# A change to a kernel

A Trainium2 kernel in raw Bass. Each change is traced through the code before it is run; then its result is given, and at the end why.

## The inputs

From the reference program:

~~~python
kernel_name = 'mk_seq_preln_d2_jaxref_r8_9f8cfd'
~~~

The reference program's inputs, by name, type and shape:

~~~text
L0_attn_x: float32 [4, 512, 256]
L0_attn_q_kernel: float32 [16, 256, 128]
L0_attn_kv_kernel: float32 [2, 8, 256, 128]
L0_attn_out_kernel: float32 [16, 128, 256]
L0_attn_q_norm_scale: float32 [128]
L0_attn_k_norm_scale: float32 [128]
L0_ffn_gate_w: float32 [16, 256]
L0_ffn_w1: float32 [16, 352, 256]
L0_ffn_w2: float32 [16, 256, 176]
L0_ffn_shared_w1: float32 [704, 256]
L0_ffn_shared_w2: float32 [256, 352]
L1_attn_Wq: float32 [256, 256]
L1_attn_Wk: float32 [256, 256]
L1_attn_Wv: float32 [256, 256]
L1_attn_Wo: float32 [256, 256]
L1_attn_bo: float32 [256]
L1_ffn_w1: float32 [1024, 256]
L1_ffn_b1: float32 [1024]
L1_ffn_w2: float32 [256, 1024]
L1_ffn_b2: float32 [256]
~~~

## The kernel

This version passes the check below. Parts that the changes do not touch are left out, as marked.

~~~python
from contextlib import ExitStack
import concourse.bass as bass
from concourse import mybir
F32 = mybir.dt.float32
F32R = mybir.dt.float32r
BF16 = mybir.dt.bfloat16
ALU = mybir.AluOpType
ACT = mybir.ActivationFunctionType
AX = mybir.AxisListType
I32 = mybir.dt.int32
P = 128
BATCHES, SEQ, D = 4, 512, 256
TT = SEQ // P
KT = D // P
NTILES = BATCHES * TT
LN_EPS = 1e-5
HEADS0, KV0, HD0 = 16, 8, 128
RMS_EPS = 1e-6
ATTN_SCALE0 = 0.08838834764831845
GROUPS = KV0
STEPS = GROUPS * TT
OLDER_STEPS = STEPS - GROUPS
K_RING, V_RING, PROB_RING, PART_RING = 2 * GROUPS, 4 * GROUPS, 4, 4
LAST_LAG = 10
FILL_STEPS = 2 * GROUPS
CHUNKS, STAGES = GROUPS + 4, 3
EXPERTS, INTER, TOP_K, SHARED = 16, 176, 6, 352
FEATS = EXPERTS * INTER + SHARED
FT = -(-FEATS // P)
ROUTE, ROUTED = 18, 17
SHARED_TILES = SHARED // P
WEIGHTED = FT - SHARED_TILES
C_RING = 3
SG_RING = 3
PIECE = 32
HEADS1, HD1 = 16, 16
PAIRS = HEADS1 // 2
HEADS_T = P // HD1
PAIRS_T = HEADS_T // 2
VW = 32
MAX_ROW = 48
STACK_RING = 4
COPIES = ((0, 0, 1), (0, 1, 0))
STACK_ROWS, HEAD_ROWS = 3 * HD1, 64
STACKED = 2 * 16
KEPT_COPIES = 2 * 3 * 16
S1_RING = 3
SCALE1 = 0.25
RAW_USES, FIRST_USES, LAST_USES = 8, 4, 6
DFF = 1024
HT = DFF // P
H_RING = 3
QUANT_EPS = 1e-8
WABS_PARTS, TERN_PARTS, SIGN_PARTS = 4, 4, 2
def build(nc, dram, out):
    with ExitStack() as ctx:
        def sem(name):
            return ctx.enter_context(nc.semaphore(name))
        def sb(name, shape, dt=F32, where=None):
            return (where or ctx).enter_context(nc.sbuf_tensor(name, shape, dt))
        ps = ctx.enter_context(nc.psum_tensor("ps", [P, 8, 512], F32))
# ... lines 62 to 89 left out
        nmax = sb("nmax", [P, 2, 2], where=part_a)
        psums = sb("psums", [P, 2, 2], where=part_a)
        rsums = sb("rsums", [P, 2, 2], where=part_a)
        prob = yT[:].rearrange("p a (b h f) -> p (a b) h f", b=2, h=2)
        probT = sb("probT", [P, 2, 2, P], where=part_a)
        parted = sb("parted", [P, PART_RING, 2, 2, P], where=part_a)
        enc = [sb(f"enc_{part}", [P, 2, 2 * P], F32R, part_a) for part in ("hi", "lo")]
        rope1 = sb("rope1", [P, 2, 3 * P], where=part_a)
        rope2 = sb("rope2", [P, 2, 3 * P], where=part_a)
        qkn = sb("qkn", [P, 2, 3 * P], where=part_a)
        cos_in, sin_in = (yT[:, i, :].rearrange("p (t f) -> p t f", t=TT) for i in range(2))
        sq = rope2
        stage = x_res[:, TT:NTILES, :].rearrange("p (s a) d -> p s (a d)", s=STAGES)
        part_a.close()
        part_b = ExitStack()
        w1moe = [sb(f"w1moe_{part}", [P, FT, KT, 2, P], F32R, part_b) for part in ("hi", "lo")]
        w2moe = [sb(f"w2moe_{part}", [P, FT, D], F32R, part_b) for part in ("hi", "lo")]
        gate = sb("gate", [P, KT, 2, EXPERTS], F32R, part_b)
        w2_in = sb("w2_in", [P, 2, D], where=part_b)
        w1_in = yT[:].rearrange("p s (c h f) -> p s c h f", c=KT, h=2)
        c_rows = sb("c_rows", [P, C_RING, SEQ], where=part_b)
        sb("gap_b0", [P, 64], where=part_b)
        lg = sb("lg", [P, TT, EXPERTS], where=part_b)
        gmax = sb("gmax", [P, TT], where=part_b)
        gate_in = lg[:, 0:KT, :]
        gsum = sb("gsum", [P, TT], where=part_b)
        ginv = sb("ginv", [P, TT], where=part_b)
        gprob = sb("gprob", [P, TT, EXPERTS + 2], where=part_b)
        gtop = sb("gtop", [P, TT, 8], where=part_b)
        gmark = sb("gmark", [P, TT, EXPERTS + 2], where=part_b)
        gexp = gmark[:, :, 0:EXPERTS]
        gmask = lg
        comb = sb("comb", [P, TT, PIECE], where=part_b)
        cT = xn[0:PIECE, 0:2, :].rearrange("p a d -> p (a d)")
        sb("gap_b1", [P, 256], where=part_b)
        sg = sb("sg", [P, SG_RING, SEQ], where=part_b)
        moe_act = [sb(f"moe_act_{part}", [P, 2, SEQ], F32R, part_b) for part in ("hi", "lo")]
        part_b.close()
        part_c = ExitStack()
        wqk1 = [sb(f"wqk1_{part}", [P, KT, 2 * D], F32R, part_c) for part in ("hi", "lo")]
        wqk1_in = sb("wqk1_in", [P, KT * 2 * D], where=part_c)
        wv1 = [sb(f"wv1_{part}", [P, KT, D], F32R, part_c) for part in ("hi", "lo")]
        wv1_in = sb("wv1_in", [P, KT * D], where=part_c)
        wo1 = sb("wo1", [P, KT, D], where=part_c)
        bo1 = sb("bo1", [P, D], where=part_c)
        b1m = sb("b1m", [P, HT], where=part_c)
        wabs = sb("wabs", [P, 2 * WABS_PARTS], where=part_c)
        wsum = sb("wsum", [P, 2], where=part_c)
        wscl = sb("wscl", [P, 2], where=part_c)
        whalf = sb("whalf", [P, 2], where=part_c)
        wmhalf = sb("wmhalf", [P, 2], where=part_c)
        xnT1 = [sb(f"xnT1_{part}", [P, KT, SEQ], F32R, part_c) for part in ("hi", "lo")]
        wm1 = sb("wm1", [P, KT, DFF], where=part_c)
        wm2 = sb("wm2", [P, HT, D], where=part_c)
        oT1 = sb("oT1", [P, 2, SEQ], where=part_c)
        oinv = sb("oinv", [P, 2, TT, 4], where=part_c)
        ones = sb("ones", [P, P], where=part_c)
        sb("gap_c1", [P, 48], where=part_c)
        qk1 = [sb(f"qk1_{part}", [P, 2, 2, SEQ], F32R, part_c) for part in ("hi", "lo")]
        qst = sb("qst", [P, STACK_RING, SEQ], F32R, part_c)
        kst = sb("kst", [P, STACK_RING, SEQ], F32R, part_c)
        v1 = sb("v1", [P, TT, HEADS1 * VW], where=part_c)
        nm1 = sb("nm1", [P, 2, TT, P], where=part_c)
        qsm = sb("qsm", [P, 2, SEQ], F32R, part_c)
        raw = sb("raw", [P, 2, SEQ], where=part_c)
        otok = sb("otok", [P, TT, D], where=part_c)
        oTn = sb("oTn", [P, KT, SEQ], where=part_c)
        pT1 = sb("pT1", [P, 2, 4, TT, SEQ], where=part_c)
        b2r = sb("b2r", [P, D], where=part_c)
        part_c.close()
        part_d = ExitStack()
        wneg = sb("wneg", [P, 2, KT * DFF], where=part_d)
        part_d.close()
        hact = sb("hact", [P, H_RING, SEQ], where=part_d)
        hact2 = [sb(f"hact_{part}", [P, H_RING, SEQ], F32R, part_d) for part in ("hi", "lo")]
        sb("gap_d", [P, 8192], where=part_d)
        wt1 = sb("wt1", [P, KT, DFF], F32R, part_d)
        wt2 = sb("wt2", [P, HT, D], F32R, part_d)
        part_d.close()
        x_loaded = [sem(f"x_loaded{i}") for i in range(3)]
        consts_loaded = sem("consts_loaded")
        tables_loaded = sem("tables_loaded")
        chunk_loaded = [sem(f"chunk_loaded{i}") for i in range(STAGES)]
        gate_loaded = sem("gate_loaded")
        comb_kept = sem("comb_kept")
        c_loaded = [sem(f"c_loaded{i}") for i in range(C_RING)]
        moe_loaded = [sem(f"moe_loaded{i}") for i in range(2)]
        moe_high, moe_split = sem("moe_high"), sem("moe_split")
        gate_high, gate_split = sem("gate_high"), sem("gate_split")
# ... lines 179 to 193 left out
        projected, squared, v0_kept = sem("projected"), sem("squared"), sem("v0_kept")
# ... lines 195 to 200 left out
        prob_turned, probT_ready, probT_parted = sem("prob_turned"), sem("probT_ready"), sem("probT_parted")
        attended, enc_high, enc_split = sem("attended"), sem("enc_high"), sem("enc_split")
        heads_used, out0_added = sem("heads_used"), sem("out0_added")
# ... lines 204 to 215 left out
        bias_added, bias2_added = sem("bias_added"), sem("bias2_added")
# ... lines 217 to 226 left out
        block = ctx.enter_context(nc.Block())
        def wait(eng, s, value):
            if not (isinstance(value, int) and value <= 0):
                eng.wait_ge(s, value)
        def alone(m):
            return m % STEPS < GROUPS
        def with_older(m):
            return m // STEPS * OLDER_STEPS + max(m % STEPS - GROUPS + 1, 0)
# ... lines 235 to 237 left out
        def slot_age(j):
            age = 1
            while sg_slot(j - age) != sg_slot(j):
                age += 1
            return age
        def owners(m):
            owner = [EXPERTS if f < SHARED else min((f - SHARED) // INTER, EXPERTS - 1) for f in range(m * P, m * P + P)]
            starts = [f for f in range(P) if f == 0 or owner[f] != owner[f - 1]]
            return [(owner[f], f, end) for f, end in zip(starts, starts[1:] + [P])]
        c_slot = lambda m: (m - SHARED_TILES) % C_RING
        def c_count(m):
            return 16 * sum(len(owners(i)) for i in range(SHARED_TILES, m + 1) if c_slot(i) == c_slot(m))
        C_COUNTS = [max(c_count(m) for m in range(SHARED_TILES, FT) if c_slot(m) == s) for s in range(C_RING)]
        def c_last(b, m):
            before = [i for i in range(SHARED_TILES, FT) if c_slot(i) == c_slot(m)]
            at = before.index(m)
            return b * WEIGHTED + before[at - 1] - SHARED_TILES + 1 if at else (b - 1) * WEIGHTED + before[-1] - SHARED_TILES + 1
        def s1_slot(p):
            return 1 if p % (2 * TT * PAIRS) == 2 * TT * PAIRS - 1 else p % (2 * TT * PAIRS) % S1_RING
        def s1_age(p):
            age = 1
            while s1_slot(p - age) != s1_slot(p):
                age += 1
            return age
        def raw_before(b):
            if isinstance(b, int) and b in (0, BATCHES):
                return -2 if b == 0 else FIRST_USES + RAW_USES * (BATCHES - 2) + LAST_USES
            return b * RAW_USES - (RAW_USES - FIRST_USES)
        MLP_LATER = {(2, 1): 3, (2, 4): 4, (2, 6): 5, (3, 0): 6, (3, 2): 7, (3, 7): 8}
        MLP_AFTER = {(0, 3): 0, (0, 7): 1, (1, 6): 2, **MLP_LATER}
        GELU_AFTER = {(1, 4): 0, (1, 5): 1, (1, 7): 2, **MLP_LATER}
        TAIL1 = 4
        SCALES_AT = (4, 5)
        SUM_AT = {(n, i): 2 * n + i // 4 for n in range(4) for i in (2, 6)}
        TERN_AT = {(5 + q // 3, 1 + 2 * (q % 3)): q for q in range(2 * TERN_PARTS)}
# ... lines 273 to 276 left out
        def _(sp):
            sp.dma_start(ident[:], dram["c_ident"]).then_inc(consts_loaded, 16)
            sp.dma_start(x_res[:, 0, :], dram["x"][0, 0:P]).then_inc(x_loaded[0], 16)
            def load_chunk(j):
                if j >= STAGES + GROUPS:
                    sp.wait_ge(wo_split, j - STAGES - GROUPS + 1)
                elif j >= STAGES:
                    sp.wait_ge(wqkv_split, j - STAGES + 1)
                src = dram["wqkv"][:, j] if j < GROUPS else dram["wo0"][:, 4 * (j - GROUPS):4 * (j - GROUPS) + 4, :]
                sp.dma_start(stage[:, j % STAGES, :], src.rearrange("p c f -> p (c f)")).then_inc(chunk_loaded[j % STAGES], 16)
            load_chunk(0)
            load_chunk(1)
            sp.dma_start(qks[:, 0:2, :], dram["qs"].unsqueeze(0).unsqueeze(0).to_broadcast((P, 2, P))
                         ).then_inc(tables_loaded, 16)
            sp.dma_start(qks[:, 2, :], dram["ks"].unsqueeze(0).to_broadcast((P, P))).then_inc(tables_loaded, 16)
            sp.dma_start(cos_in, dram["c_cos"]).then_inc(tables_loaded, 16)
            sp.dma_start(sin_in, dram["c_sin"]).then_inc(tables_loaded, 16)
            sp.dma_start(older[:], dram["c_older"]).then_inc(older_loaded, 16)
            for j in range(2, STAGES):
                load_chunk(j)
            sp.dma_start(x_res[:, 1:TT, :], dram["x"][0, P:SEQ].rearrange("(t p) d -> p t d", p=P)).then_inc(x_loaded[1], 16)
            for j in range(STAGES, CHUNKS):
                load_chunk(j)
            sp.wait_ge(wo_split, CHUNKS - GROUPS)
            sp.dma_start(x_res[:, TT:NTILES, :], dram["x"][1:BATCHES].rearrange("b (t p) d -> p (b t) d", p=P)
                         ).then_inc(x_loaded[2], 16)
            for which in range(2):
                sp.dma_start(copies[:, which, :, STACK_ROWS:HEAD_ROWS, :],
                             dram["c_rows"][which].unsqueeze(0).unsqueeze(0).to_broadcast(
                                 (2, HEADS_T, HEAD_ROWS - STACK_ROWS, SEQ))).then_inc(rows_kept, 16)
            wait(sp, out0_added, BATCHES * TT)
            sp.dma_start(gate_in, dram["gate"]).then_inc(gate_loaded, 16)
            def keep_comb(b):
                sp.wait_ge(route_step, b * ROUTE + (3 + ROUTE))
                sp.dma_start(comb_rows[b], cT[0:EXPERTS + 1, :]).then_inc(comb_kept, 16)
                sp.wait_ge(comb_kept, 16 * (b + 1))
            def spread_rows(b, m):
                if b >= 1 or m >= SHARED_TILES + C_RING:
                    sp.wait_ge(weighted, c_last(b, m))
                for row, first, end in owners(m):
                    sp.dma_start(c_rows[first:end, c_slot(m), :],
                                 comb_rows[b, row].unsqueeze(0).to_broadcast((end - first, SEQ))
                                 ).then_inc(c_loaded[c_slot(m)], 16)
            def keep_copies(b, tile):
                if b >= 1:
                    for s in range(STACK_RING):
                        sp.wait_ge(stacked[s], STACKED * (2 * (b - 1) + tile + 1))
                for which in range(2):
                    if b == 0:
                        sp.wait_ge(qk1_split, 2 * tile + which + 1)
                    else:
                        sp.wait_ge(raw_used, (raw_before(b) if tile else raw_before(b - 1) + 4) + which + 1)
                    for copy, part in enumerate(COPIES[which]):
                        sp.dma_start(copies[tile, which, :, copy * HD1:(copy + 1) * HD1, :],
                                     qk1[part][:, tile, which, :].bitcast(F32)).then_inc(copies_kept[tile], 16)
            def stack_pair(b, n):
                k = b * PAIRS + n
                if n % PAIRS_T == 0:
                    sp.wait_ge(copies_kept[n // PAIRS_T], KEPT_COPIES * (b + 1))
                if k >= STACK_RING:
                    sp.wait_ge(st_ready, (k - STACK_RING + 1) * 2 * TT)
                for which, dst in enumerate((qst, kst)):
                    h = n % PAIRS_T * 2
                    sp.dma_start(dst[:, n % STACK_RING, :].bitcast(F32),
                                 copies[n // PAIRS_T, which, h:h + 2].rearrange("h r f -> (h r) f")
                                 ).then_inc(stacked[n % STACK_RING], 16)
            for j in range(FT + 4):
                if j < FT:
                    if j >= 2:
                        sp.wait_ge(moe_split, j - 1)
                    sp.dma_start(w1_in[:, j % 2], dram["w1moe"][:, j]).then_inc(moe_loaded[j % 2], 16)
                    sp.dma_start(w2_in[:, j % 2, :], dram["w2moe"][:, j]).then_inc(moe_loaded[j % 2], 16)
                if j == SHARED_TILES + 4:
                    keep_comb(0)
                if j >= SHARED_TILES + 4:
                    spread_rows(0, j - 4)
            for b in range(1, BATCHES):
                keep_comb(b)
                for m in range(SHARED_TILES, FT):
                    if b == BATCHES - 1 and m == 12:
                        sp.wait_ge(gu_ready, b * FT + 11)
                        sp.dma_start(wqk1_in[:], dram["wqk1"]).then_inc(wqk1_loaded, 16)
                        sp.dma_start(wv1_in[:], dram["wv1"]).then_inc(wv1_loaded, 16)
                        sp.dma_start(wo1[:], dram["wo1"]).then_inc(c_rest_loaded, 16)
                        sp.dma_start(bo1[:], dram["bo1"].unsqueeze(0).to_broadcast((P, D))).then_inc(c_rest_loaded, 16)
                    spread_rows(b, m)
                    if b == BATCHES - 1:
                        if m == 21:
                            sp.wait_ge(rows_kept, 2 * 16)
                            keep_copies(0, 0)
                        if m == 22:
                            stack_pair(0, 0)
                            stack_pair(0, 1)
                        if m == 23:
                            keep_copies(0, 1)
            for b in range(BATCHES):
                if b >= 1:
                    keep_copies(b, 0)
                for n in range(2 if b == 0 else 0, PAIRS):
                    if b >= 1 and n == PAIRS_T:
                        keep_copies(b, 1)
                    stack_pair(b, n)
            sp.dma_start(b2r[:], dram["b2"].unsqueeze(0).to_broadcast((P, D))).then_inc(b2_loaded, 16)
            for b in range(BATCHES):
                for half in range(2):
                    t = 2 * half
                    sp.wait_ge(y_added, (BATCHES + b) * TT + t + 2)
                    sp.dma_start(out[b, t * P:(t + 2) * P].rearrange("(t p) d -> p t d", p=P),
                                 x_res[:, b * TT + t:b * TT + t + 2, :]).then_inc(out_stored, 16)
            sp.wait_ge(out_stored, 16 * 2 * BATCHES)
        @block.gpsimd
        def _(pool):
            nc.gpsimd.memset(minus_half[:], -0.5).then_inc(half_set, 1)
            nc.gpsimd.memset(eps_sum[:], HD0 * RMS_EPS).then_inc(half_set, 1)
            pool.dma_start(ident_b[:], dram["c_ident"]).then_inc(masks_loaded, 16)
            pool.dma_start(causal[:], dram["c_causal"]).then_inc(masks_loaded, 16)
            pool.wait_ge(half_set, 2)
            def rstd(i):
                pool.wait_ge(ln_var, i + 1)
                nc.gpsimd.tensor_tensor(ln_rs[:], ln_ve[:], minus_half[:, 0:TT], ALU.pow).then_inc(ln_rstd, 1)
            def tile_rms(b, t):
                pool.wait_ge(tile_var, b * TT + t + 1)
                nc.gpsimd.tensor_tensor(ln_rs[:, t % TT:t % TT + 1], ln_ve[:, t % TT:t % TT + 1], minus_half[:, 0:1], ALU.pow
                                        ).then_inc(tile_rstd, 1)
            def split_wo(j):
                pool.wait_ge(chunk_high, j + 1)
                c = 4 * (j - GROUPS)
                nc.gpsimd.tensor_tensor(wo[1][:, c:c + 4, :].rearrange("p h f -> p (h f)"), stage[:, j % STAGES, :],
                                        wo[0][:, c:c + 4, :].rearrange("p h f -> p (h f)"), ALU.subtract).then_inc(wo_split, 1)
            def part_probT(b, n, new, old):
                m = n - 7
# ... lines 408 to 431 left out
            def tables(t):
                h2 = HD0 // 2
                three = lambda table, half: table[:, t:t + 1, half].to_broadcast((P, 3, half.stop - half.start))
                nc.gpsimd.tensor_tensor(cos3[:, t], three(cos_in, slice(0, HD0)), qks[:], ALU.mult).then_inc(tables_ready, 1)
                nc.gpsimd.tensor_tensor(sin3[:, t, :, 0:h2], three(sin_in, slice(0, h2)), qks[:, :, h2:HD0], ALU.mult
                                        ).then_inc(tables_ready, 1)
                nc.gpsimd.tensor_tensor(sin3[:, t, :, h2:HD0], three(sin_in, slice(h2, HD0)), qks[:, :, 0:h2], ALU.mult
                                        ).then_inc(tables_ready, 1)
# ... lines 440 to 454 left out
            for n in range(LAST_LAG):
                part_probT(BATCHES, n, False, True)
            pool.wait_ge(out0_added, BATCHES * TT)
            for i in range(1, BATCHES + 1):
                rstd(i)
            def add_bias(b):
                xs = x_res[:, b * TT:(b + 1) * TT, :]
                nc.gpsimd.tensor_tensor(xs, xs, bo1[:].unsqueeze(1).to_broadcast((P, TT, D)), ALU.add
                                        ).then_inc(bias_added, 1)
            pool.wait_ge(gu_ready, (BATCHES - 1) * FT + 21)
            nc.gpsimd.memset(v1[:], 0.0).then_inc(c_consts_ready, 1)
# ... lines 466 to 474 left out
            def norm_apply(i, b):
                pool.wait_ge(xn_turned, i * KT + 1)
                pool.wait_ge(ln_rstd, i + 1)
                for t in range(TT):
                    nc.gpsimd.tensor_scalar(xn[:, t, :], x_res[:, b * TT + t, :], bn_mv[:, t, 0:1], ln_rs[:, t:t + 1],
                                            ALU.subtract, ALU.mult).then_inc(xn_ready, 1)
            def low_part(b, off, parts, high, highs):
                pool.wait_ge(raw_kept, raw_before(b) + off + 1)
                pool.wait_ge(high, highs)
                nc.gpsimd.tensor_tensor(parts[1], raw[:, off % 2, :], parts[0], ALU.subtract).then_inc(raw_used, 1)
            def low_tile(b, off, batch, tile, which):
                low_part(b, off, [x[:, tile, which, :] for x in qk1], qk1_high, batch * 4 + 2 * tile + which + 1)
            def add_out(b, off, half):
                pool.wait_ge(raw_kept, raw_before(b) + off + 1)
                xs = x_res[:, (b - 1) * TT + 2 * half:(b - 1) * TT + 2 * half + 2, :].rearrange("p t d -> p (t d)")
                nc.gpsimd.tensor_tensor(xs, raw[:, off % 2, :], xs, ALU.add).then_inc(raw_used, 1)
            def sign_weights():
                pool.wait_ge(quant_step, 2 * WABS_PARTS + 5)
                for q in range(2 * SIGN_PARTS):
                    i, at = q // SIGN_PARTS, slice(q % SIGN_PARTS * (KT * DFF // SIGN_PARTS),
                                                   (q % SIGN_PARTS + 1) * (KT * DFF // SIGN_PARTS))
                    nc.gpsimd.tensor_scalar(wneg[:, i, at], (wm1, wm2)[i][:].rearrange("p a f -> p (a f)")[:, at],
                                            wmhalf[:, i:i + 1], None, ALU.is_lt).then_inc(below_ready, 1)
            for b in range(BATCHES):
# ... lines 499 to 506 left out
                if b + 1 < BATCHES:
                    pool.wait_ge(xn_ready, i * TT + TT)
                    add_bias(b + 1)
                    name, dst = (("wm1", wm1), ("wm2", wm2), ("b1m", b1m))[b]
                    pool.dma_start(dst[:], dram[name]).then_inc(wd_loaded, 16)
                for c in range(KT):
                    low_part(b, 2 + c, [x[:, c, :] for x in xnT], xnT_high, i * KT + c + 1)
# ... lines 514 to 523 left out
            def add_bias2(b):
                pool.wait_ge(xn_ready, (2 * BATCHES + b) * TT + TT)
                xs = x_res[:, b * TT:(b + 1) * TT, :]
                nc.gpsimd.tensor_tensor(xs, xs, b2r[:].unsqueeze(1).to_broadcast((P, TT, D)), ALU.add
                                        ).then_inc(bias2_added, 1)
# ... lines 529 to 538 left out
        def _(dve):
            V = nc.vector
            def x_tile(b, t):
                return x_res[:, bass.ds(b * TT + t, 1), :].rearrange("p a d -> p (a d)")
            def norm_stats(i, b, tiles=range(TT)):
                for t in tiles:
                    V.bn_stats(bn_st[:, t, :], x_tile(b, t)).then_inc(ln_stats, 1)
                if TT - 1 in tiles:
                    dve.wait_ge(ln_stats, i * TT + TT)
                    V.memset(spare[:, 0:1], 0.0)
                    for t in range(TT):
                        V.bn_aggr(bn_mv[:, t, :], bn_st[:, t, :]).then_inc(ln_aggr, 1)
                    dve.wait_ge(ln_aggr, i * TT + TT)
                    V.tensor_scalar(ln_ve[:], bn_mv[:, :, 1], LN_EPS, None, ALU.add).then_inc(ln_var, 1)
            def norm_apply(i, b, tiles=range(TT)):
                if 0 in tiles:
                    dve.wait_ge(ln_rstd, i + 1)
                    dve.wait_ge(xn_turned, i * KT + 1)
                for t in tiles:
                    V.tensor_scalar(xn[:, t, :], x_tile(b, t), bn_mv[:, t, 0:1], ln_rs[:, t:t + 1],
                                    ALU.subtract, ALU.mult).then_inc(xn_ready, 1)
            def split_xnT(i):
                for c in range(KT):
                    dve.wait_ge(xnT_high, i * KT + c + 1)
                    V.tensor_tensor(xnT[1][:, c, :], ps[:, c, :], xnT[0][:, c, :], ALU.subtract
                                    ).then_inc(xnT_ready, 1)
            V.memset(spare[:, 0:1], 0.0).then_inc(xn_turned, 1)
            def tile_stats_of(b, t):
                i = t % TT
                V.bn_stats(bn_st[:, i, :], x_tile(b, t)).then_inc(tile_stats, 1)
                dve.wait_ge(tile_stats, b * TT + t + 1)
                V.memset(spare[:, 0:1], 0.0)
                V.bn_aggr(bn_mv[:, i, :], bn_st[:, i, :]).then_inc(tile_aggr, 1)
                dve.wait_ge(tile_aggr, b * TT + t + 1)
                V.tensor_scalar(ln_ve[:, i:i + 1], bn_mv[:, i, 1:2], LN_EPS, None, ALU.add).then_inc(tile_var, 1)
            def tile_apply(b, t):
                i = t % TT
                dve.wait_ge(tile_rstd, b * TT + t + 1)
                V.tensor_scalar(xn[:, i, :], x_tile(b, t), bn_mv[:, i, 0:1], ln_rs[:, i:i + 1],
                                ALU.subtract, ALU.mult).then_inc(tile_normed, 1)
            def tile_low(b, t):
                at = slice(t % TT * P, (t % TT + 1) * P)
                dve.wait_ge(tile_high, b * TT + t + 1)
                V.tensor_tensor(xnT[1][:, :, at], ps[:, 2, 0:D].rearrange("p (c f) -> p c f", c=KT), xnT[0][:, :, at],
                                ALU.subtract).then_inc(tile_ready, 1)
# ... lines 584 to 586 left out
            def split_wqkv(g):
                dve.wait_ge(chunk_high, g + 1)
                V.tensor_tensor(wqkv[1][:, g].rearrange("p c f -> p (c f)"), stage[:, g % STAGES, :],
                                wqkv[0][:, g].rearrange("p c f -> p (c f)"), ALU.subtract).then_inc(wqkv_split, 1)
# ... lines 591 to 598 left out
            def turned_in(table, half):
                return table[:, 0:1, half].to_broadcast((P, 3, H2))
# ... lines 601 to 608 left out
            def attention_step(b, n, new, old, following):
# ... lines 610 to 684 left out
                if valid(m) and m % GROUPS == GROUPS - 1:
                    dve.wait_ge(heads_used, k0 + m + 1)
                    V.tensor_tensor(x_tile(b, m // GROUPS), ps[:, 7, 0:D], x_tile(b, m // GROUPS), ALU.add
                                    ).then_inc(out0_added, 1)
            dve.wait_ge(older_loaded, 16)
            for n in range(STEPS):
# ... lines 691 to 696 left out
            for n in range(STEPS):
                attention_step(BATCHES - 1, n, True, True, False)
                if n == STEPS - 7:
                    dve.wait_ge(out0_added, TT)
                    norm_stats(0, 0)
                if n == STEPS - 4:
# ... lines 703 to 709 left out
            dve.wait_ge(route_step, 2)
            V.memset(comb[:, :, EXPERTS:EXPERTS + 1], 1.0).then_inc(route_step, 1)
            dve.wait_ge(route_step, 3)
            def route(b, ahead):
                links = [0 if ahead else ROUTED]
                def link(ins, wait_now=True):
                    links[0] += 1
                    ins.then_inc(route_step, 1)
                    if wait_now:
                        dve.wait_ge(route_step, b * ROUTE + (3 + links[0]))
# ... lines 720 to 744 left out
            def add_out(b):
                dve.wait_ge(y_used, b * FT + FT)
                for t in range(TT):
                    V.tensor_tensor(x_tile(b, t), ps[:, 4 + t // 2, (t % 2) * D:(t % 2 + 1) * D], x_tile(b, t),
                                    ALU.add).then_inc(y_added, 1)
            def expert_step(b, j, new, old, first=False, last=False):
# ... lines 751 to 757 left out
                def gated():
                    dve.wait_ge(silu_ready, b * FT + j + 1)
                    s = sg_slot(j)
                    V.tensor_tensor(sg[:, s, :], ps[:, 2 + j % 2, :], sg[:, s, :], ALU.mult).then_inc(gated_ready, 1)
                m = weighted_tile(j)
                if m is not None and (new if m >= 0 else old):
# ... lines 764 to 772 left out
                    V.tensor_tensor(moe_act[1][:, m % FT % 2, :], sg[:, s, :], moe_act[0][:, m % FT % 2, :],
                                    ALU.subtract).then_inc(act_ready, 1)
                    if new and j == FT and not last:
                        split_xnT(b + 1)
# ... lines 777 to 786 left out
            def split_moe(j):
                dve.wait_ge(moe_high, j + 1)
                V.tensor_tensor(w1moe[1][:, j], w1_in[:, j % 2], w1moe[0][:, j], ALU.subtract)
                V.tensor_tensor(w2moe[1][:, j, :], w2_in[:, j % 2, :], w2moe[0][:, j, :], ALU.subtract
                                ).then_inc(moe_split, 1)
            def split_weights(count, w, w_in):
                dve.wait_ge(wc_high, count)
                V.tensor_tensor(w[1][:].rearrange("p c f -> p (c f)"), w_in[:], w[0][:].rearrange("p c f -> p (c f)"),
                                ALU.subtract).then_inc(wc_split, 1)
            def split_tile(b, tile, which, bank=0):
                dve.wait_ge(qk1_high, b * 4 + (2 * tile + which + 1))
                V.tensor_tensor(qk1[1][:, tile, which, :], ps[:, bank, :], qk1[0][:, tile, which, :], ALU.subtract
                                ).then_inc(qk1_split, 1)
            def first_heads(j):
                if j in (16, 17):
                    c = j - 16
                    dve.wait_ge(xnT_high, BATCHES * KT + c + 1)
                    V.tensor_tensor(xnT1[1][:, c, :], ps[:, 6, :], xnT1[0][:, c, :], ALU.subtract
                                    ).then_inc(xnT_ready, 1)
                if j in (18, 19, 20, 21):
                    split_tile(0, (j - 18) // 2, (j - 18) % 2, 6)
            dve.wait_ge(gate_high, 1)
            V.tensor_tensor(gate[:, :, 1, :], gate_in, gate[:, :, 0, :], ALU.subtract).then_inc(gate_split, 1)
            split_moe(0)
            split_moe(1)
            for j in range(FT + 1):
                expert_step(0, j, True, False, True)
            for b in range(1, BATCHES - 1):
                for j in range(FT + 1):
                    expert_step(b, j, True, True)
            for j in range(FT + 1):
                expert_step(BATCHES - 1, j, True, True, False, True)
                if j == 14:
                    split_weights(1, wqk1, wqk1_in)
                if j == 15:
                    split_weights(2, wv1, wv1_in)
            def pair_step(b, n, new, old, following, places=range(2 * TT)):
                kb, kq, i_next = b * PAIRS, b * (PAIRS // 2), b + BATCHES + 1
# ... lines 825 to 862 left out
            def ternary_scales():
                dve.wait_ge(wabs_summed, 1)
                V.reduce_sum(wsum[:], ps[:, 0, 0:2 * WABS_PARTS].rearrange("p (i q) -> p i q", i=2), AX.X
                             ).then_inc(quant_step, 1)
                dve.wait_ge(quant_step, 2 * WABS_PARTS + 2)
                V.tensor_scalar(wscl[:], wsum[:], 1.0 / (DFF * D), QUANT_EPS, ALU.mult, ALU.max
                                ).then_inc(quant_step, 1)
                dve.wait_ge(quant_step, 2 * WABS_PARTS + 3)
                V.tensor_scalar(whalf[:], wscl[:], 0.5, None, ALU.mult).then_inc(quant_step, 1)
                V.tensor_scalar(wmhalf[:], wscl[:], -0.5, None, ALU.mult).then_inc(quant_step, 1)
                dve.wait_ge(quant_step, 2 * WABS_PARTS + 5)
            def weight_sums(q):
                i, wide = q // WABS_PARTS, KT * DFF // WABS_PARTS
                V.tensor_reduce(wabs[:, q:q + 1], flat[i][:, q % WABS_PARTS * wide:(q % WABS_PARTS + 1) * wide],
                                AX.X, ALU.add, apply_absolute_value=True).then_inc(quant_step, 1)
            def ternary_weights(q):
                i, wide = q // TERN_PARTS, KT * DFF // TERN_PARTS
                at = slice(q % TERN_PARTS * wide, (q % TERN_PARTS + 1) * wide)
                dve.wait_ge(below_ready, q * SIGN_PARTS // TERN_PARTS + 1)
                V.scalar_tensor_tensor(tern[i][:, at], flat[i][:, at], whalf[:, i:i + 1], wneg[:, i, at],
                                       ALU.is_gt, ALU.subtract).then_inc(quantized, 1)
            V.memset(ones[:], 1.0).then_inc(quant_step, 1)
            expert_step(BATCHES, 0, False, True)
# ... lines 886 to 940 left out
        def _(act):
            A = nc.scalar.activation
            def keep_xnT(i):
                for c in range(KT):
                    act.wait_ge(xn_turned, i * KT + c + 2)
                    A(xnT[0][:, c, :], ps[:, c, :], ACT.Copy).then_inc(xnT_high, 1)
            def tile_keep(b, t):
                at = slice(t % TT * P, (t % TT + 1) * P)
                act.wait_ge(tile_turned, b * TT + t + 1)
                A(xnT[0][:, :, at], ps[:, 2, 0:D].rearrange("p (c f) -> p c f", c=KT), ACT.Copy).then_inc(tile_high, 1)
            def split_chunk(j):
                act.wait_ge(chunk_loaded[j % STAGES], 16 * (j // STAGES + 1))
                dst = wqkv[0][:, j].rearrange("p c f -> p (c f)") if j < GROUPS else (
                    wo[0][:, 4 * (j - GROUPS):4 * (j - GROUPS) + 4, :].rearrange("p h f -> p (h f)"))
                A(dst, stage[:, j % STAGES, :], ACT.Copy).then_inc(chunk_high, 1)
            split_chunk(0)
            tile_keep(0, 0)
            split_chunk(1)
            def attention_step(b, n, new, old, following):
# ... lines 960 to 962 left out
                if valid(m):
                    k, s = k0 + m, m % 2
                    act.wait_ge(prob_turned, k + 1)
                    if old or m >= 2:
                        act.wait_ge(attended, k - 1)
                    if old or m >= 3:
                        act.wait_ge(probT_parted, b * OLDER_STEPS + with_older(m - 2))
                    A(probT[:, s], ps[:, 5, 0:2 * P].rearrange("p (h f) -> p h f", h=2), ACT.Copy).then_inc(probT_ready, 1)
                m = n - 9
                if valid(m):
                    k, s = k0 + m, m % 2
                    act.wait_ge(attended, k + 1)
                    if old or m >= 2:
                        act.wait_ge(heads_used, k - 1)
                    A(enc[0][:, s, :], ps[:, 6, 0:2 * P], ACT.Copy).then_inc(enc_high, 1)
                if new:
                    k, s = k0 + n, n % 2
                    act.wait_ge(projected, k + 1)
                    if old or n >= 2:
                        act.wait_ge(rotated, k - 1)
                    A(sq[:, s, :], ps[:, s, 0:3 * P], ACT.Square).then_inc(squared, 1)
                    if old:
                        act.wait_ge(attended, k - V_RING + GROUPS + 1)
                    A(v0[:, n % V_RING, :], ps[:, s, 3 * P:4 * P], ACT.Copy).then_inc(v0_kept, 1)
                m = n - 2
                if valid(m):
# ... lines 989 to 1002 left out
                if valid(m):
# ... lines 1004 to 1009 left out
                    if old or m >= PROB_RING:
                        act.wait_ge(prob_turned, k - PROB_RING + 1)
                    for h in range(2):
                        ins = A(prob[:, m % PROB_RING, h, :], ps[:, 3 + s, (2 * h + 1) * P:(2 * h + 2) * P], ACT.Exp,
# ... lines 1014 to 1028 left out
            def split_moe(j):
                act.wait_ge(moe_loaded[j % 2], 32 * (j // 2 + 1))
                A(w1moe[0][:, j], w1_in[:, j % 2], ACT.Copy)
                A(w2moe[0][:, j, :], w2_in[:, j % 2, :], ACT.Copy).then_inc(moe_high, 1)
            def expert_step(b, j, new, old, first=False, last=False):
                if first and j + 2 < FT:
                    split_moe(j + 2)
                m = weighted_tile(j)
                if m is not None and (new if m >= 0 else old):
# ... lines 1038 to 1043 left out
                    if old or m >= 2:
                        act.wait_ge(y_used, k - age + 1)
                    A(moe_act[0][:, m % FT % 2, :], sg[:, sg_slot(m), :], ACT.Copy).then_inc(act_high, 1)
                if last:
                    first_heads(j - 1)
                if new and j == FT and not last:
                    keep_xnT(b + 1)
                if new and j == 0:
                    act.wait_ge(route_step, b * ROUTE + 3 + 3)
                    A(gexp, lg[:], ACT.Exp).then_inc(gate_exp, 1)
                if new and j < FT:
                    silu(b, j, old)
            def silu(b, j, old):
                k, age = b * FT + j, slot_age(j)
                act.wait_ge(gu_ready, k + 1)
                if old or j >= age:
                    act.wait_ge(act_ready, k - age + 1)
                A(sg[:, sg_slot(j), :], ps[:, j % 2, :], ACT.Silu).then_inc(silu_ready, 1)
            def split_weights(loaded, w, w_in):
                act.wait_ge(loaded, 16)
                A(w[0][:].rearrange("p c f -> p (c f)"), w_in[:], ACT.Copy).then_inc(wc_high, 1)
            def split_tile(b, tile, which, bank=0, old=True):
                if old and which == 0:
                    act.wait_ge(copies_kept[tile], KEPT_COPIES * b)
                act.wait_ge(qk1_ready, b * 4 + (2 * tile + which + 1))
                A(qk1[0][:, tile, which, :], ps[:, bank, :], ACT.Copy).then_inc(qk1_high, 1)
            def keep_values(b, half, old, bank=0):
                if old and half == 0:
                    act.wait_ge(o1_ready, b * (PAIRS // 2))
                act.wait_ge(v_ready, 2 * b + half + 1)
                A(v1[:, 2 * half:2 * half + 2, :].rearrange("p t (h c) -> p t h c", h=HEADS1)[:, :, :, 0:HD1],
                  ps[:, bank, :].rearrange("p (t h c) -> p t h c", t=2, h=HEADS1), ACT.Copy).then_inc(v_kept, 1)
            def first_heads(j):
                if j in (16, 17):
                    c = j - 16
                    act.wait_ge(xn_turned, BATCHES * KT + c + 2)
                    A(xnT1[0][:, c, :], ps[:, 6, :], ACT.Copy).then_inc(xnT_high, 1)
                if j in (18, 19, 20, 21):
                    split_tile(0, (j - 18) // 2, (j - 18) % 2, 6, False)
                if j in (22, 23):
                    act.wait_ge(c_consts_ready, 2)
                    keep_values(0, j - 22, False, 6)
            act.wait_ge(gate_loaded, 16)
            A(gate[:, :, 0, :], gate_in, ACT.Copy).then_inc(gate_high, 1)
            split_moe(0)
            split_moe(1)
            for j in range(FT + 1):
                expert_step(0, j, True, False, True)
            for b in range(1, BATCHES - 1):
                for j in range(FT + 1):
                    expert_step(b, j, True, True)
            for j in range(FT + 1):
                expert_step(BATCHES - 1, j, True, True, False, True)
                if j == 13:
                    split_weights(wqk1_loaded, wqk1, wqk1_in)
                if j == 14:
                    split_weights(wv1_loaded, wv1, wv1_in)
            expert_step(BATCHES, 0, False, True)
            expert_step(BATCHES, 1, False, True)
            def keep_raw(b, off):
                wait(act, raw_used, raw_before(b) + off - 1)
                A(raw[:, off % 2, :], ps[:, 0, :], ACT.Copy).then_inc(raw_kept, 1)
            def pair_step(b, n, new, old, following, places=range(2 * TT)):
                kb, kq = b * PAIRS, b * (PAIRS // 2)
                valid = lambda m: new if m >= 0 else old
                for i in places:
# ... lines 1110 to 1123 left out
                    if old and (n, i) in (((3, 2), (3, 4)) if new else ((3, 0), (3, 2))):
                        c = i // 2 - 1 if new else i // 2
                        act.wait_ge(on_turned, KT * b - 1 + c)
                        A(oTn[:, c, :], ps[:, 0, :], ACT.Copy).then_inc(oTn_ready, 1)
                    if new and (n, i) in ((3, 6), (4, 0)):
                        j, c = b + BATCHES + 1, n - 3
                        act.wait_ge(xn_turned, j * KT + c + 2)
                        A(xnT[0][:, c, :], ps[:, 0, :], ACT.Copy).then_inc(xnT_high, 1)
                        keep_raw(b, 2 + c)
                    if following and (n, i) in ((4, 5), (5, 3)):
# ... lines 1134 to 1139 left out
                    if n % 2 == 0 and i == 4 and valid((n - 4) // 2):
                        u = (n - 4) // 2
                        act.wait_ge(o1_ready, kq + u + 1)
                        if old or u >= 2:
                            act.wait_ge(o1_turned, kq + u - 1)
                        A(oT1[:, u % 2, :], ps[:, 6, :], ACT.Copy).then_inc(oT1_kept, 1)
            act.wait_ge(c_rest_loaded, 2 * 16)
            for n in range(PAIRS):
# ... lines 1148 to 1154 left out
            def mlp_step(b, f, new, old, following):
                if new and f < HT:
# ... lines 1157 to 1162 left out
                    if old or f >= age:
                        act.wait_ge(h_used, k - age + 1)
                    A(hact2[0][:, s, :], hact[:, s, :], ACT.Copy).then_inc(h_high, 1)
                if following and f == HT:
                    keep_xnT(b + 2 * BATCHES + 1)
# ... lines 1168 to 1178 left out
        def _(pe):
            MM, T = nc.tensor.matmul, nc.tensor.transpose
            def split_product(out, left, right, first, last):
                MM(out, left[0], right[1], start=first, stop=False, skip_group_check=True)
                MM(out, left[1], right[0], start=False, stop=False, skip_group_check=True)
                return MM(out, left[0], right[0], start=False, stop=last, skip_group_check=True)
            def turn_xn(i):
                pe.wait_ge(xn_ready, i * TT + TT)
                for c in range(KT):
                    for t in range(TT):
                        ins = T(ps[:, c, t * P:(t + 1) * P], xn[:, t, c * P:(c + 1) * P], ident[:])
                    ins.then_inc(xn_turned, 1)
            pe.wait_ge(consts_loaded, 16)
            def turn_tile(b, t):
                i = t % TT
                pe.wait_ge(tile_normed, b * TT + t + 1)
                for c in range(KT):
                    ins = T(ps[:, 2, c * P:(c + 1) * P], xn[:, i, c * P:(c + 1) * P], ident[:])
                ins.then_inc(tile_turned, 1)
# ... lines 1198 to 1301 left out
                def down(m):
                    pe.wait_ge(act_ready, b * FT + m + 1)
                    if old and m == 0:
                        pe.wait_ge(y_added, b * TT)
                    for t in range(TT):
                        ins = split_product(ps[:, 4 + t // 2, t % 2 * D:(t % 2 + 1) * D],
                                            [a[:, m % FT % 2, t * P:(t + 1) * P] for a in moe_act],
                                            [w[:, m % FT, :] for w in w2moe],
                                            m % FT == 0 and t % 2 == 0, m % FT == FT - 1 and t % 2 == 1)
                    ins.then_inc(y_used, 1)
# ... lines 1312 to 1353 left out
            def project_tile(b, tile, which, bank=0, xnT=xnT):
                at = which * D + tile * P
                for c in range(KT):
                    ins = split_product(ps[:, bank, :], [w[:, c, at:at + P] for w in wqk1],
                                        [x[:, c, :] for x in xnT], c == 0, c == KT - 1)
                ins.then_inc(qk1_ready, 1)
            def project_values(b, half, bank=0, xnT=xnT):
                for t in (2 * half, 2 * half + 1):
                    for c in range(KT):
                        ins = split_product(ps[:, bank, t % 2 * D:(t % 2 + 1) * D], [x[:, c, t * P:(t + 1) * P] for x in xnT],
                                            [w[:, c, :] for w in wv1], c == 0, c == KT - 1)
                ins.then_inc(v_ready, 1)
            def turn_chunk(i, c):
                if c == 0:
                    pe.wait_ge(xn_ready, i * TT + TT)
                for t in range(TT):
                    ins = T(ps[:, 0, t * P:(t + 1) * P], xn[:, t, c * P:(c + 1) * P], ident[:])
                ins.then_inc(xn_turned, 1)
            def turn_out(b, c):
                for t in range(TT):
                    ins = T(ps[:, 0, t * P:(t + 1) * P], otok[:, t, c * P:(c + 1) * P], ident[:])
                ins.then_inc(on_turned, 1)
            def project_out(b, half):
                for t in (2 * half, 2 * half + 1):
                    for c in range(KT):
                        ins = MM(ps[:, 0, (t % 2) * D:(t % 2 + 1) * D],
                                 oTn[:, c, t * P:(t + 1) * P], wo1[:, c, :], start=c == 0, stop=c == KT - 1)
                ins.then_inc(out1_ready, 1)
# ... lines 1382 to 1582 left out
def kernel(**inputs):
# ... lines 1584 to 1586 left out
    def tiles(a, k):
        return np.ascontiguousarray(a.reshape(k, P, -1).transpose(1, 0, 2))
# ... lines 1589 to 1608 left out
    arrays["gate"] = tiles(g["L0_ffn_gate_w"].T, KT)
# ... lines 1610 to 1631 left out
    feeds, dram = {}, {}
    for name, a in arrays.items():
        a = np.ascontiguousarray(a)
        feeds[f"in_{name}"] = a
        dram[name] = nc.dram_tensor(f"in_{name}", a.shape, mybir.dt.from_np(a.dtype), kind="ExternalInput").ap()
    dram["copies"] = nc.dram_tensor("copies", (2, 2, HEADS_T, HEAD_ROWS, SEQ), F32, kind="Internal").ap()
    dram["comb_rows"] = nc.dram_tensor("comb_rows", (BATCHES, EXPERTS + 1, SEQ), F32, kind="Internal").ap()
    out = nc.dram_tensor("out_x", (BATCHES, SEQ, D), F32, kind="ExternalOutput").ap()
# ... lines 1640 to 1643 left out
~~~

## The check

Each version is built for the chip and then run in the instruction-level simulator with its race detector on. The run must end, and the outputs must be finite and agree with the reference within bounds. A version can fail by a data race, a semaphore race, a deadlock, NaN or inf, wrong values, a read of memory that it has not written, or a refusal by the build. The simulator fills memory that was never written with NaN and refuses most reads of bytes that still belong to an earlier tile.

## Change 1, to the kernel above

~~~diff
--- before.py
+++ after.py
@@ -102,16 +102,16 @@
         stage = x_res[:, TT:NTILES, :].rearrange("p (s a) d -> p s (a d)", s=STAGES)
         part_a.close()
         part_b = ExitStack()
+        gate = sb("gate", [P, KT, 2, EXPERTS], F32R, part_b)
+        gate_in = sb("gate_in", [P, KT, EXPERTS], where=part_b)
         w1moe = [sb(f"w1moe_{part}", [P, FT, KT, 2, P], F32R, part_b) for part in ("hi", "lo")]
         w2moe = [sb(f"w2moe_{part}", [P, FT, D], F32R, part_b) for part in ("hi", "lo")]
-        gate = sb("gate", [P, KT, 2, EXPERTS], F32R, part_b)
         w2_in = sb("w2_in", [P, 2, D], where=part_b)
         w1_in = yT[:].rearrange("p s (c h f) -> p s c h f", c=KT, h=2)
         c_rows = sb("c_rows", [P, C_RING, SEQ], where=part_b)
-        sb("gap_b0", [P, 64], where=part_b)
+        sb("gap_b0", [P, 32], where=part_b)
         lg = sb("lg", [P, TT, EXPERTS], where=part_b)
         gmax = sb("gmax", [P, TT], where=part_b)
-        gate_in = lg[:, 0:KT, :]
         gsum = sb("gsum", [P, TT], where=part_b)
         ginv = sb("ginv", [P, TT], where=part_b)
         gprob = sb("gprob", [P, TT, EXPERTS + 2], where=part_b)
@@ -304,8 +304,12 @@
                 sp.dma_start(copies[:, which, :, STACK_ROWS:HEAD_ROWS, :],
                              dram["c_rows"][which].unsqueeze(0).unsqueeze(0).to_broadcast(
                                  (2, HEADS_T, HEAD_ROWS - STACK_ROWS, SEQ))).then_inc(rows_kept, 16)
-            wait(sp, out0_added, BATCHES * TT)
-            sp.dma_start(gate_in, dram["gate"]).then_inc(gate_loaded, 16)
+            sp.wait_ge(projected, BATCHES * STEPS)
+            sp.dma_start(gate_in[:], dram["gate"]).then_inc(gate_loaded, 16)
+            sp.wait_ge(prob_turned, BATCHES * STEPS)
+            for j in range(2):
+                sp.dma_start(w1_in[:, j], dram["w1moe"][:, j]).then_inc(moe_loaded[j], 16)
+            sp.wait_ge(out0_added, BATCHES * TT)
             def keep_comb(b):
                 sp.wait_ge(route_step, b * ROUTE + (3 + ROUTE))
                 sp.dma_start(comb_rows[b], cT[0:EXPERTS + 1, :]).then_inc(comb_kept, 16)
@@ -344,7 +348,7 @@
                 if j < FT:
                     if j >= 2:
                         sp.wait_ge(moe_split, j - 1)
-                    sp.dma_start(w1_in[:, j % 2], dram["w1moe"][:, j]).then_inc(moe_loaded[j % 2], 16)
+                        sp.dma_start(w1_in[:, j % 2], dram["w1moe"][:, j]).then_inc(moe_loaded[j % 2], 16)
                     sp.dma_start(w2_in[:, j % 2, :], dram["w2moe"][:, j]).then_inc(moe_loaded[j % 2], 16)
                 if j == SHARED_TILES + 4:
                     keep_comb(0)
@@ -806,7 +810,7 @@
                 if j in (18, 19, 20, 21):
                     split_tile(0, (j - 18) // 2, (j - 18) % 2, 6)
             dve.wait_ge(gate_high, 1)
-            V.tensor_tensor(gate[:, :, 1, :], gate_in, gate[:, :, 0, :], ALU.subtract).then_inc(gate_split, 1)
+            V.tensor_tensor(gate[:, :, 1, :], gate_in[:], gate[:, :, 0, :], ALU.subtract).then_inc(gate_split, 1)
             split_moe(0)
             split_moe(1)
             for j in range(FT + 1):
@@ -1084,7 +1088,7 @@
                     act.wait_ge(c_consts_ready, 2)
                     keep_values(0, j - 22, False, 6)
             act.wait_ge(gate_loaded, 16)
-            A(gate[:, :, 0, :], gate_in, ACT.Copy).then_inc(gate_high, 1)
+            A(gate[:, :, 0, :], gate_in[:], ACT.Copy).then_inc(gate_high, 1)
             split_moe(0)
             split_moe(1)
             for j in range(FT + 1):
~~~

### Trace

1. The hunks in order.
   - Allocation: `gate` moves from behind `w2moe` to the front of `part_b`. `gate_in` becomes its own tensor behind it, where before it was a view of `lg`. `gap_b0` shrinks from 64 to 32 floats.
   - SP: the `gate_in` DMA now waits on `projected` instead of `out0_added`. The `w1_in` loads for j = 0, 1 go out after `prob_turned`, and the `out0_added` wait follows them.
   - SP loop: the `w1_in` load moves under `if j >= 2`, while `w2_in` stays for every j.
   - DVE and ACT: `gate_in[:]` replaces `gate_in`.

2. Sizes per partition.
   - `gate` is 2·2·16·4 = 256 bytes and `gate_in` is 2·16·4 = 128, so `w1moe` and `w2moe` start 384 bytes later.
   - Taking the old 256 bytes out from behind `w2moe` leaves `w2_in` and `c_rows` 128 bytes later.
   - `gap_b0` gives back 32·4 = 128, so `lg` and everything after it keep their addresses. The total does not grow.

3. Does the early `gate_in` DMA overwrite live attention data? It waits for `projected` = 4·32 = 128, the count after the last projection. The old occupant of those bytes is declared in lines 62 to 89, which are left out. The position suits a projection weight, but the printed lines do not settle it.

4. Can `w1_in`, a view of `yT`, be loaded while `prob` is in use? `prob` is also a view of `yT`, written by ACT Exp and read by the transposes that raise `prob_turned`. `sp.wait_ge(prob_turned, BATCHES * STEPS)` asks for all 128, so the Exp writes and the PE reads are behind it. `cos_in` and `sin_in`, also in `yT`, feed pool's table building, long before the last projection.

5. Does ACT start `split_moe(0)` too early, now that `gate_loaded` no longer implies `out0_added`? It waits `moe_loaded[0]` ≥ 32·(0 // 2 + 1) = 32. The early `w1_in` DMA gives 16 and the `w2_in` DMA, issued after `sp.wait_ge(out0_added, BATCHES * TT)`, gives the other 16. A DMA adds 16 in all, so 32 needs both. For j = 1 the same holds on `moe_loaded[1]`. For j = 2 the pair follows `moe_split` ≥ 1, the count reaches 64, and ACT asks 64. At j = 24 the count on slot 0 is 13·32 = 416 and ACT asks 32·13 = 416. These counts agree.

6. Are the new operands legal? `gate_in[:]` is [P, 2, 16] fp32 in SBUF, the same shape as `gate[:, :, 0, :]`. ACT Copy and DVE subtract both accept it. DVE reads `gate` high after `gate_high`, and the DMA is the named writer of `gate_in` before either read.

7. `part_c` begins at the same base as `part_b` and is untouched, so which `part_b` bytes now sit under each `part_c` tensor? Offsets in `part_c`: `wqk1` 0 to 8192, `wqk1_in` to 12288, `wv1` to 16384, `wv1_in` to 18432, `wo1` to 20480, `bo1` to 21504. `b1m` and `wabs` take 32 bytes each, reaching 21568. The four 8-byte tensors take 32 bytes packed, or 128 if each is rounded to 32. Then come `xnT1` 8192, `wm1` 8192, `wm2` 8192, `oT1` 4096, `oinv` 128, `ones` 512 and `gap_c1` 192. `qk1_hi` therefore begins at 51200 with rounding, or 51104 without.

8. In `part_b`, `w1moe_hi` is 25 tiles (FT = ceil(3168 / 128) = 25) of 2·2·128·4 = 2048 bytes, 51200 in all. Before the change it spanned 0 to 51200, so with rounding `qk1_hi` began exactly where `w1moe_lo` began. After the change it spans 384 to 51584. `qk1_hi` from 51200 covers its last 384 bytes: tile 24, c = 1, second half h = 1, columns 32 to 127. Packed without rounding, the overlap would be 480 bytes, columns 8 to 127. In the old packed case it would have been only columns 104 to 127.

9. Are those columns padding? Tile 24 starts at feature 3072 and FEATS is 3168, so columns 0 to 95 are real and only 96 to 127 are padding. Columns 32 to 95 belong to `owner` min((f − 352) // 176, 15) = 15, a live expert.

10. When are they overwritten and when read? In the last batch ACT runs `first_heads(j - 1)` inside `expert_step`. At j = 19 it calls `split_tile(0, 0, 0, 6, False)`, whose `A(qk1[0][:, tile, which, :], ...)` writes `qk1_hi` bytes 0 to 2048, the overlap included. `silu(b, 19)` comes after it on the same queue. PE's gate/up product for j = 24 needs `w1moe` tile 24. It writes bank 24 % 2 = 0, which ACT's `silu` for j = 22 must first read, per `A(sg..., ps[:, j % 2, :], ACT.Silu)`. The exact PE wait is in the left-out part of `expert_step`, but any passing guard of that bank puts the read after silu 22, and the ACT queue is FIFO, so the write at step 19 comes first.

11. Is this a race instead? The write waits `qk1_ready`, which PE raises after batch 2's use of tile 24, and the later read is behind ACT's silu chain. Both sides are ordered, so the result is the same on every schedule. No later `split_moe` reloads the tile, because `first` is true only for b = 0.

12. How large is the effect? Batch 3's second-half product (h = 1) for 64 real features takes 128 input rows from projected q values instead of weights. These are finite and written, so there is no NaN and no unwritten read. They enter expert 15's contribution for every token routed there and go through `y_added` into `x_res`. The error is of the order of the activations, not of rounding.

13. Do the other shifted neighbours hold? `wqk1_hi` now lies over `gate`, and is written at j = 13 of batch 3. ACT's `gexp` for batch 3 waited `route_step` b·18 + 6 at j = 0, after the last logits from `gate`. `wqk1_in` up to `bo1` end at 21504, which is 21120 inside `w1moe_hi`, tile 10. `gu_ready` ≥ b·FT + 11 covers tiles 0 to 10. `xnT1` and the `v1` memset fall 384 bytes lower inside `w1moe`, in tiles that finish no later than before. Only the boundary at the end of `w1moe_hi` moved the wrong way.

14. Weighing. The certain fault is `qk1_hi` overwriting the tail of `w1moe_hi` tile 24 in the last batch, five steps before its use, ordered and finite. The occupant question of step 3 stays open and is weaker, since the wait fits it. The forecast is that the run ends and the last batch's output disagrees with the reference.

Verdict before the run: it gives wrong values (chance of passing: 6 in 100).

### Result

The version read memory that it had not written, or went out of bounds.

~~~text
RuntimeError: Attempt to read data for sbuf tensor w1moe_hi (id: 47) accessed memory that's potentially conflicting with
  - qk1_hi (line 60, 
~~~

## Trying a fix

Steps 7 to 10 found it: the message's `w1moe_hi` (id 47) read meets bytes of `qk1_hi`, at 51200 inside the shifted 384 to 51584; its tail is cut. The repair must return `w1moe_hi` to 0 to 51200; putting both gate tensors behind it keeps the early load.

~~~diff
--- before.py
+++ after.py
@@ -103,7 +103,8 @@
         part_a.close()
         part_b = ExitStack()
+        w1moe = [sb("w1moe_hi", [P, FT, KT, 2, P], F32R, part_b)]
         gate = sb("gate", [P, KT, 2, EXPERTS], F32R, part_b)
         gate_in = sb("gate_in", [P, KT, EXPERTS], where=part_b)
-        w1moe = [sb(f"w1moe_{part}", [P, FT, KT, 2, P], F32R, part_b) for part in ("hi", "lo")]
+        w1moe.append(sb("w1moe_lo", [P, FT, KT, 2, P], F32R, part_b))
         w2moe = [sb(f"w2moe_{part}", [P, FT, D], F32R, part_b) for part in ("hi", "lo")]
         w2_in = sb("w2_in", [P, 2, D], where=part_b)
~~~

`w1moe_hi` again ends where `qk1_hi` begins. The gate tensors take 51200 to 51584, and batch 3's logits are done with them before ACT writes `qk1_hi` at j = 19. `w1moe_lo` and all behind it keep the failing version's addresses, so the total is unchanged. Two risks remain: the unprinted `part_a` occupant at 51200, likely `wqkv`, must be free after `projected`, and `w2moe_lo` still ends 384 bytes higher, under `pT1`. Chance of passing: 80 in 100.

The patched version passed the check.

The patched version passed, so this layout holds in the simulator; it was not run on a chip. The patch cures the fault, adds no wait and keeps the early loads. The cause's "must return `w1moe_hi` to 0 to 51200" is too strong: a later start for `qk1_hi` could also part the two. The forecast guessed that the left-out occupant at 51200 is `wqkv`; the pass does not name it.

## Why change 1 failed

The rule comes from the message and the check's text: most reads are refused when another tensor has since taken their bytes. Before the change the shared address protected the tile: `w1moe_hi` ended where `qk1_hi` began.

A chip would be harmed too, by the code's own arithmetic: the last batch would multiply by q values in place of gate/up weights. This was not run, and the PE wait that puts the read of tile 24 after ACT's write is in lines that are left out.

The trace in hindsight. Steps 7 to 10 reached the real cause. Step 12 went wrong: "These are finite and written, so there is no NaN and no unwritten read."

It assumed that the simulator objects only to bytes nobody wrote. The check printed with the kernel says that it also refuses most reads of bytes that still belong to an earlier tile, so it goes by ownership as well. The run stopped at the read and no output was compared. Step 14 then ranked wrong values first, although that effect could only appear after the refused read.

Step 7 also left open whether small tensors are rounded. The message fits the rounded layout: packed, `qk1_hi` would have overlapped `w1moe_hi` before the change as well, and that kernel passed.

The question of step 3, about the former occupant under `gate_in`, did not stop the failing version, which ran on to the refused read. The patched version loads `gate_in` just as early at other bytes, and passed. That says nothing about the chip.

To carry over. When a tensor is inserted ahead of others in one of several overlaid allocation lists, recompute every boundary against the other list and check who last uses the bytes that newly overlap. Where a later tensor claims them before that use, this simulator refuses most such reads by ownership, even if the bytes hold finite data.
